# A change to a kernel

A Trainium2 kernel in raw Bass. Each change is traced through the code before it is run; then its result is given, and at the end why.

## The inputs

The reference program's inputs, by name, type and shape:

~~~text
x: float32 [1250, 512]
src: int32 [21250]
dst: int32 [21250]
edge_attr_64: float32 [21250, 64]
L0_gnn_W1: float32 [1088, 512]
L0_gnn_b1: float32 [512]
L0_gnn_W2: float32 [512, 512]
L0_gnn_b2: float32 [512]
L0_gnn_W3: float32 [1024, 512]
L0_gnn_b3: float32 [512]
L0_gnn_W4: float32 [512, 512]
L0_gnn_b4: float32 [512]
L0_gnn_gamma: float32 [512]
L0_gnn_beta: float32 [512]
L1_gnn_W_l: float32 [512, 512]
L1_gnn_b_l: float32 [512]
L1_gnn_W_r: float32 [512, 512]
L1_gnn_gamma: float32 [512]
L1_gnn_beta: float32 [512]
L2_gnn_W1: float32 [512, 512]
L2_gnn_b1: float32 [512]
L2_gnn_W2: float32 [512, 512]
L2_gnn_b2: float32 [512]
L3_gnn_W1: float32 [512, 512]
L3_gnn_b1: float32 [512]
L3_gnn_W2: float32 [512, 512]
L3_gnn_b2: float32 [512]
~~~

## The kernel

This version passes the check below. Parts that the changes do not touch are left out, as marked.

~~~python
import concourse.bass as bass
from concourse import mybir
from contextlib import ExitStack
F32 = mybir.dt.float32
F32R = mybir.dt.float32r
F16 = mybir.dt.float16
I32 = mybir.dt.int32
ACT = mybir.ActivationFunctionType
ALU = mybir.AluOpType
AX = mybir.AxisListType
P = 128
N = 1250
D = 512
KD = D // P
E = 21250
ED = 64
R = -(-N // P)
NP = R * P
LASTR = N - (R - 1) * P
TE = 4
# ... lines 21 to 23 left out
LASTE = E - (NB - 1) * BE
PADE = 1 << 20
DROWS = NP + P
W = 42
NQ = 3
NC = 427
WQ = W * NQ
MAXPASS = -(-N // W)
FAR = 4096.0
PER_W = (1 << 16) // W + 1
# ... lines 34 to 40 stand in the diff
    def __init__(self, k, lead, half, it2=None, total=NB):
        self.k, self.it2, self.total = k, it2, total
        self.lead, self.half = lead, half
    def at(self, off):
        return Blk(self.k + off, self.lead, self.half, self.it2, self.total)
    def real(self):
        assert self.it2 is None or self.k >= 0
        return self.it2 is not None or 0 <= self.k < self.total
    def count(self, per, part=None):
        return self.lead * per + (self.k * per + (per if part is None else part))
    def slot_count(self, per):
        return self.half * per + (self.k // 2 + 1) * per
# ... lines 53 to 55 left out
    def number(self):
        return self.k if self.it2 is None else self.it2 + self.k
FIRST_STEP, LOOP_FROM, LOOP_TO, LAST_STEP = -3, 6, NB - 5, NB + 2
assert (LOOP_TO - LOOP_FROM + 1) % 2 == 0
def steps(eng, p, body):
# ... lines 61 to 63 left out
    with eng.Fori(0, (LOOP_TO - LOOP_FROM + 1) // 2) as it:
        it2 = eng.snap(it * 2)
        lead2, half2 = eng.snap(lead + it2), eng.snap(half + it)
        for u in range(2):
            body(Blk(LOOP_FROM + u, lead2, half2, it2))
# ... lines 69 to 74 left out
def cols(r, n=D):
    return bass.ds(r * n, n)
def gnn(nc, x, src, dst, eaT, w0a, w0b, w0c, b01, w02, b02, w03, b03, w04, b04, g0, be0,
        w1l, b1l, w1r, g1, be1, w21, b21, w22, b22, w31, b31, w32, b32, out):
    top = ExitStack()
    with top:
        def sb(name, shape, dt=F32, ctx=top):
            return ctx.enter_context(nc.sbuf_tensor(name, shape, dt))
        def pb(name, shape, ctx):
            return ctx.enter_context(nc.psum_tensor(name, shape, F32))
        def sem(name, ctx=top):
# ... lines 86 to 88 left out
        p_dram = dram("p_dram", [NP, D])
        q_dram = dram("q_dram", [NP, D])
        agg_dram = dram("agg_dram", [DROWS, D])
        adj_dram = dram("adj_dram", [DROWS, NQ * NC])
        adjT_dram = dram("adjT_dram", [R * P, NP])
        ident = sb("ident", [P, P])
        deg = sb("deg", [P, R])
        rdeg = sb("rdeg", [P, R])
        nrdeg = sb("nrdeg", [P, R])
        has = sb("has", [P, R])
        eps_col = sb("eps_col", [P, 1])
        half_pi = sb("half_pi", [P, 1])
        slow = sb("slow", [1, 1], I32)
# ... lines 102 to 121 left out
        X = sb("X", [P, R * D])
        U_hi, U_lo = sb("U_hi", [P, R * D], F32R), sb("U_lo", [P, R * D], F32R)
        w_raw = sb("w_raw_n", [P, 2 * KD, D])
        w_hi, w_lo = sb("w_hi_n", [P, 2 * KD, D], F32R), sb("w_lo_n", [P, 2 * KD, D], F32R)
# ... lines 126 to 128 left out
        Y = sb("Y", [P, R * D])
# ... lines 130 to 134 left out
def prepare(nc, sb, pb, prep_sem, ident, eps_col, half_pi, relT, srcT, qT, idx_all, base_f, base_i, npass, iota_src,
            w2_hi, w2_lo, wc_hi, wc_lo, b2, x, src, dst, w0a, w0b, w0c, b01, w02, b02, p_dram, q_dram, agg_dram, adj_dram):
    with ExitStack() as ctx:
# ... lines 138 to 144 left out
        w_raw, w2_raw = sb("w_raw", [P, 2 * KD, D], F32, ctx), sb("w2_raw", [P, KD, D], F32, ctx)
        wc_raw = sb("wc_raw", [P, D], F32, ctx)
        w_hi, w_lo = sb("w_hi", [P, 2 * KD, D], F32R, ctx), sb("w_lo", [P, 2 * KD, D], F32R, ctx)
# ... lines 148 to 160 left out
        w_in, x_in, p_out, q_out = ([prep_sem(f"prep_{n}{i}") for i in range(2)] for n in ("w_in", "x_in", "p_out", "q_out"))
# ... lines 162 to 317 left out
def edge_phase(nc, sb, pb, sem, sems_to_clear, ident, half_pi, relT, srcT, qT, idx_all, base_f, base_i, npass, iota_src,
               w2_hi, w2_lo, wc_hi, wc_lo, b2, p_dram, q_dram, agg_dram, adj_dram, eaT):
    HB = 2 * BE
    with ExitStack() as ctx:
# ... lines 322 to 338 left out
        ps_adj, ps_agg = pb("ps_adj", [P, D], ctx), pb("ps_agg", [P, D], ctx)
# ... lines 340 to 357 left out
        with nc.Block() as block:
# ... lines 359 to 376 left out
                def wait(s, v):
                    pool.wait_ge(s, v)
                    pool.sem_inc(turn, 1)
# ... lines 380 to 578 left out
            def _(pe):
                t = nc.tensor
                def first(b, f):
                    if b.real():
# ... lines 583 to 591 left out
                        for i, w in enumerate((wc_hi, wc_lo)):
                            last = t.matmul(out, w[:, f * P:(f + 1) * P], ea_parts[:, b.slot, :], start=False, stop=(i == 1))
                        last.then_inc(pre_ready, 1)
                def adjacency(b):
                    if b.real():
# ... lines 597 to 599 left out
                        for k in range(TE):
                            last = t.matmul(ps_adj[:, 0:NC], oh_win[:, b.slot, k, :], oh_src[:, b.slot, k, :], start=(k == 0), stop=(k == TE - 1))
                        last.then_inc(adj_ready, 1)
                def sums(b):
                    if b.real():
# ... lines 605 to 607 left out
                        for k in range(TE):
                            for i, m in enumerate((m_hi, m_lo)):
                                last = t.matmul(ps_agg[:, :], oh_winr[:, b.slot, k, :], m[:, cols(k)], start=(k == 0 and i == 0),
                                                stop=(k == TE - 1 and i == 1))
                        last.then_inc(agg_ready, 1)
                def second(b, c):
                    if b.real():
# ... lines 615 to 618 left out
                        elif b.at(-1).real():
                            pe.wait_ge(x2_evac, b.at(-1).count(TE, c + 3))
                        for k in range(KD):
                            e = slice(k * BE + c * P, k * BE + (c + 1) * P)
                            for i, (h, w) in enumerate(((hT_hi, w2_hi), (hT_hi, w2_lo), (hT_lo, w2_hi))):
                                last = t.matmul(ps_x2[c % 2][:, :], h[:, b.slot, e], w[:, k, :], start=(k == 0 and i == 0),
                                                stop=(k == KD - 1 and i == 2))
                        last.then_inc(x2_ready, 1)
# ... lines 627 to 638 left out
def tile_steps(eng, first, last, body, lo=2, hi=R - 3):
    for k in range(first, lo):
        body(Blk(k, 0, 0, total=R))
    with eng.Fori(0, (hi - lo + 1) // 2) as it:
        it2 = eng.snap(it * 2)
        for u in range(2):
            body(Blk(lo + u, it2, it, it2, total=R))
    for k in range(hi + 1, last + 1):
        body(Blk(k, 0, 0, total=R))
assert R % 2 == 0 and R >= 6
def three_products(nc, ps, a_hi, a_lo, w_hi, w_lo, first, last):
    for k in range(KD):
        for i, (a, w) in enumerate(((a_hi, w_hi), (a_hi, w_lo), (a_lo, w_hi))):
            ins = nc.tensor.matmul(ps[:, :], a[:, k * P:(k + 1) * P], w[:, k, :], start=(first and k == 0 and i == 0),
                                   stop=(last and k == KD - 1 and i == 2))
    return ins
def bcast(vec):
    return vec.rearrange("(a d) -> a d", a=1).to_broadcast([P, D])
def by_slices(w):
    return w.rearrange("(k p) d -> p k d", p=P)
def split_weights_hi(a, act, w_in, w_raw, w_hi, w_hi_ready, loads=1, halves=(0, 1)):
    for i in halves:
        act.wait_ge(w_in[i], 16 * loads)
        a.copy(w_hi[:, i * KD:(i + 1) * KD, :], w_raw[:, i * KD:(i + 1) * KD, :]).then_inc(w_hi_ready, 1)
def split_weights_lo(v, dve_, w_raw, w_hi, w_lo, w_hi_ready, w_lo_ready, halves=(0, 1), before=0):
    for n, i in enumerate(halves):
        c = slice(i * KD, (i + 1) * KD)
        dve_.wait_ge(w_hi_ready, before + n + 1)
        v.tensor_tensor(w_lo[:, c, :], w_raw[:, c, :], w_hi[:, c, :].bitcast(F32), ALU.subtract).then_inc(w_lo_ready, 1)
def first_layer(nc, sb, pb, sem, ident, half_pi, eps_col, X, U_hi, U_lo, Z, w_raw, w_hi, w_lo, x, deg, rdeg, nrdeg, has, slow,
                agg_dram, adj_dram, adjT_dram, w03, b03, w04, b04, g0, be0, w_next, w_next_in, adjT, adj_first):
    with ExitStack() as ctx:
        b3, b4 = sb("b3", [P, D], F32, ctx), sb("b4", [P, D], F32, ctx)
        rows = [sb(f"n0_{n}", [P, 2, D], F32, ctx) for n in ("xs", "ag")]
        T_hi = [sb(f"n0_T_hi{i}", [P, 2, D], F32R, ctx) for i in range(2)]
        T_lo = [sb(f"n0_T_lo{i}", [P, 2, D], F32R, ctx) for i in range(2)]
        adj_in, adjT_sb = sb("adj_in", [P, 2, NP], F32, ctx), sb("adjT_sb", [P, 2, NP], F32, ctx)
# ... lines 676 to 704 stand in the diff
        with nc.Block() as block:
            @block.sync
            def _(sp):
                def step(s):
                    b = s.at(2)
                    if b.real():
                        if b.at(-2).real():
                            sp.wait_ge(T_ready, b.at(-2).count(2))
                        sp.dma_start(rows[0][:, b.slot, :], x[bass.ds(b.number() * P, P), :]).then_inc(row_in[b.slot], 16)
                        sp.dma_start(rows[1][:, b.slot, :], agg_dram[bass.ds(b.number() * P, P), :]).then_inc(row_in[b.slot], 16)
                        if b.at(-2).real():
                            sp.wait_ge(aT_ready, b.at(-2).count(1))
                            sp.wait_ge(d_ready, b.at(-2).count(1))
                        sp.dma_start(adj_in[:, b.slot, :], adj_dram[bass.ds(b.number() * P, P), 0:NP]).then_inc(a_in[b.slot], 16)
                    if s.real():
                        sp.dma_start(X[:, cols(s.number())], x[bass.ds(s.number() * P, P), :]).then_inc(x_in, 16)
# ... lines 721 to 739 stand in the diff
                for i in range(2):
# ... lines 741 to 746 stand in the diff
                        if b.at(-2).real():
                            act.wait_ge(z_out, b.at(-2).count(1))
                        for i in range(2):
                            if s.it2 is None and s.k == -1:
# ... lines 751 to 756 stand in the diff
                        act.sem_inc(turn, 1)
                        a.activation(TH[:, cols(b.number())], Z[:, cols(b.number())], ACT.Sigmoid, scale=-1.0).then_inc(sig, 1)
                        act.wait_ge(sig, b.count(1))
                        act.sem_inc(turn, 1)
                        a.activation(TH[:, cols(b.number())], TH[:, cols(b.number())], ACT.Arctan).then_inc(atan, 1)
                    if s.real():
                        if s.at(-2).real():
# ... lines 764 to 804 stand in the diff
                def wait(s, v):
# ... lines 806 to 845 stand in the diff
                            dve_.wait_ge(c_in, 32)
                        dve_.wait_ge(z_out, b.count(1))
                        v.tensor_tensor(Z[:, cols(b.number())], ps_out[:, :], b3[:, :], ALU.add).then_inc(z_ready, 1)
                    b = s.at(1)
                    if b.real():
                        for i in range(2):
                            if s.it2 is None and s.k == -1:
                                split_weights_lo(v, dve_, w_raw, w_hi, w_lo, w_hi_ready, w_lo_ready, (i,), i)
                            dve_.wait_ge(hi_ready, b.count(2, i + 1))
                            v.tensor_tensor(T_lo[i][:, b.slot, :], ps_T[i][b.slot][:, :], T_hi[i][:, b.slot, :].bitcast(F32),
                                            ALU.subtract).then_inc(lo_ready, 1)
                    if s.real():
                        dve_.wait_ge(a_in[s.slot], s.slot_count(16))
# ... lines 859 to 946 stand in the diff
                        for i in range(2):
                            for k in range(KD):
                                last = t.transpose(ps_T[i][b.slot][:, k * P:(k + 1) * P], rows[i][:, b.slot, k * P:(k + 1) * P], ident[:, :])
                            last.then_inc(T_ready, 1)
                def step(s):
                    first = s.it2 is None and s.k == 0
                    if not first:
                        turn_both(s.at(1))
                    if s.real():
                        pe.wait_ge(a_in[s.slot], s.slot_count(16))
                        if s.at(-1).real():
                            pe.wait_ge(aT_evac, s.at(-1).count(1))
                        for k in range(R):
                            last = t.transpose(ps_adj[:, k * P:(k + 1) * P], adj_in[:, s.slot, k * P:(k + 1) * P], ident[:, :])
                        last.then_inc(aT_ready, 1)
                        if s.at(-1).real():
                            pe.wait_ge(z_ready, s.at(-1).count(1))
                        for i in range(2):
                            if first:
                                pe.wait_ge(w_lo_ready, i + 1)
# ... lines 967 to 1012 stand in the diff
    "bn_dve", "dg_ready", "sh_dg_ready", "sc_out", "tsc_ready", "tbe_ready", "act_ready", "xb_ready", "xk_ready",
    "y_part", "y_ready", "st_ready", "mv_ready", "sd_ready", "rs_ready", "x_new", "stored", "keep_ready", "wsum", "turn",
    *(f"a_in{r}" for r in range(2, R)))
def graph_layers(nc, sb, pb, sems, ident, eps_col, X, U_hi, U_lo, Y, w_raw, w_hi, w_lo, rdeg, nrdeg, has, slow,
                 adjT, adj_first, adjT_dram, w_in, b1l, g1, be1, w21, b21, w22, b22, w31, b31, w32, b32, out):
    with ExitStack() as ctx:
        adjT_rest = sb("adjT_rest", [P, R - 2, NP], F32, ctx)
        xT_hi, xT_lo = sb("xT_hi_n", [P, 2, D], F32R, ctx), sb("xT_lo_n", [P, 2, D], F32R, ctx)
        y, tmp, t_be = (sb(n, [P, 2, D], F32, ctx) for n in ("y_n", "tmp_n", "t_be"))
        vec = [sb(f"vec{i}", [P, D], F32, ctx) for i in range(3)]
# ... lines 1023 to 1026 left out
        st, mv = sb("st_n", [P, 2, 6], F32, ctx), sb("mv_n", [P, 2, 2], F32, ctx)
        sd, rs = sb("sd_n", [P, 2], F32, ctx), sb("rs_n", [P, 2], F32, ctx)
        keep = sb("keep", [P, R], F32, ctx)
        ps_m, ps_T, ps_a, ps_b = ([pb(f"ps_{n}{u}", [P, D], ctx) for u in range(2)] for n in ("sum", "turn", "u", "own"))
        ps_yT = [ps_a[1], ps_b[1]]
        (v_in, v_sum, g_in, raw_in0, raw_in1, split_hi, split_lo, ones_ready, m_out, T_ready, xhi_ready, xlo_ready, u_out, r_out,
         uhi_ready, ulo_ready, r_kept, ya_ready, yb_ready, yT_ready, yst_ready, agg_c, sd_c_ready, bn_dve, dg_ready, sh_dg_ready,
         sc_out, tsc_ready, tbe_ready, act_ready, xb_ready, xk_ready, y_part, y_ready, st_ready, mv_ready, sd_ready,
         rs_ready, x_new, stored, keep_ready, wsum, turn, *a_in) = sems
        def no(layer, r):
            return (layer - 1) * R + r
# ... lines 1038 to 1044 stand in the diff
                for t, b in ((vec[0], b1l), (vec[1], b21), (vec[2], b22)):
                    sp.dma_start(t[:, :], bcast(b)).then_inc(v_in, 16)
                for r in range(2, R):
                    sp.dma_start(adjT_rest[:, r - 2, :], adjT_dram[r * P:(r + 1) * P, :]).then_inc(a_in[r - 2], 16)
                    if r == 3:
                        sp.dma_start(slot_w(w_raw, 0), by_slices(w22)).then_inc(raw_in0, 16)
                        for t, b in ((gcol, g1), (bcol, be1)):
                            sp.dma_start(t[:, :], b.rearrange("(k p) -> p k", p=P), allow_slow_non_contiguous=True).then_inc(g_in, 16)
                sp.wait_ge(split_lo, 1)
                sp.dma_start(slot_w(w_raw, 1), by_slices(w21)).then_inc(raw_in1, 16)
                sp.wait_ge(split_lo, 2)
                sp.dma_start(slot_w(w_raw, 0), by_slices(w32)).then_inc(raw_in0, 16)
                sp.wait_ge(split_lo, 3)
                sp.dma_start(slot_w(w_raw, 1), by_slices(w31)).then_inc(raw_in1, 16)
# ... lines 1059 to 1061 left out
                for r in range(R):
                    sp.wait_ge(x_new, no(3, r) + 1)
                    n = P if r < R - 1 else LASTR
                    sp.dma_start(out[r * P:r * P + n, :], X[0:n, cols(r)]).then_inc(stored, 16)
                sp.wait_ge(stored, 16 * R)
            @block.scalar
            def _(act):
                a = nc.scalar
                def high(layer, r):
# ... lines 1071 to 1073 left out
                    act.wait_ge(T_ready, n + 1)
                    a.copy(xT_hi[:, n % 2, :], ps_T[n % 2][:, :]).then_inc(xhi_ready, 1)
                def u_high(layer, r):
                    act.wait_ge(u_out, un(layer, r) + 1)
                    a.copy(U_hi[:, cols(r)], ps_a[r % 2][:, :]).then_inc(uhi_ready, 1)
                def deviation(n):
                    act.wait_ge(mv_ready, n + 1)
                    a.activation(sd[:, n % 2:n % 2 + 1], mv[:, n % 2, 1:2], ACT.Sqrt, bias=eps_col[:, :]).then_inc(sd_ready, 1)
                def weights(i):
                    a.copy(slot_w(w_hi, i), slot_w(w_raw, i)).then_inc(split_hi, 1)
# ... lines 1084 to 1095 left out
                a.activation(sd_c[:, :], mv_c[:, :, 1], ACT.Sqrt, bias=eps_col[:, :]).then_inc(sd_c_ready, 1)
                act.wait_ge(bn_dve, 4)
                act.sem_inc(turn, 1)
                for k in range(KD):
                    a.activation(tmp[:, 1, k * P:(k + 1) * P], ident[:, :], ACT.Identity, scale=sh_c[:, k:k + 1]).then_inc(sh_dg_ready, 1)
                def own_kept(r):
                    act.wait_ge(r_out, no(2, r) + 1)
                    a.copy(Y[:, cols(r)], ps_b[r % 2][:, :]).then_inc(r_kept, 1)
# ... lines 1104 to 1134 left out
            def _(pool):
                g = nc.gpsimd
                def wait(s, v):
                    pool.wait_ge(s, v)
                    pool.sem_inc(turn, 1)
# ... lines 1140 to 1150 left out
            def _(dve_):
                v = nc.vector
                def low(layer, r):
# ... lines 1154 to 1171 left out
                def reciprocal(n):
                    dve_.wait_ge(sd_ready, n + 1)
                    v.reciprocal(rs[:, n % 2:n % 2 + 1], sd[:, n % 2:n % 2 + 1]).then_inc(rs_ready, 1)
# ... lines 1175 to 1434 left out
~~~

## The check

Each version is built for the chip and then run in the instruction-level simulator with its race detector on. The run must end, and the outputs must be finite and agree with the reference within bounds. A version can fail by a data race, a semaphore race, a deadlock, NaN or inf, wrong values, a read of memory that it has not written, or a refusal by the build. The simulator fills memory that was never written with NaN and refuses most reads of bytes that still belong to an earlier tile.

## Change 1, to the kernel above

~~~diff
--- before.py
+++ after.py
@@ -34,7 +34,7 @@
 assert all(i * PER_W >> 16 == i // W for i in range(N))
 assert WQ <= P <= NC and NP <= NQ * NC
 EXACT = 4096
-SIN_TILES = (2, 6)
+SIN_FIRST = 6
 EPS = 1e-5
 HALF_PI = 1.5707963267948966
 class Blk:
@@ -676,29 +676,31 @@
         TH = sb("TH", [P, R * D], F32, ctx)
         adj_flat, adjT_flat = (t[:, :, :].rearrange("p u n -> p (u n)") for t in (adj_in, adjT_sb))
         us, y_out = rows
-        y_in, y_sc, gam, bet = (adjT_flat[:, cols(i)] for i in range(4))
-        xn = [t[:, cols(4)] for t in (adj_flat, adjT_flat)]
-        xb4, xbet = (adj_flat[:, i * D:(i + 2) * D].rearrange("p (u d) -> p u d", d=D) for i in (0, 2))
+        y_in, y_sc = (adjT_flat[:, cols(i)] for i in range(2))
+        xb4, xbet = (a[:, i * D:(i + 2) * D].rearrange("p (u d) -> p u d", d=D) for a, i in ((adj_flat, 0), (adjT_flat, 3)))
+        gam, bet = adj_flat[:, cols(2)], adj_flat[:, cols(4)]
         st = [sb(f"n0_st{i}", [P, 6], F32, ctx) for i in range(2)]
-        mv = [sb(f"n0_mv{i}", [P, 2], F32, ctx) for i in range(2)]
-        sd = [sb(f"n0_sd{i}", [P, 1], F32, ctx) for i in range(2)]
-        rs = [sb(f"n0_rs{i}", [P, 1], F32, ctx) for i in range(2)]
-        nmr = sb("n0_nmr", [P, 1], F32, ctx)
+        mv = [sb(f"n0_mv{i}", [P, 2, 2], F32, ctx) for i in range(2)]
+        sd = [sb(f"n0_sd{i}", [P, 2], F32, ctx) for i in range(2)]
+        rs = [sb(f"n0_rs{i}", [P, 2], F32, ctx) for i in range(2)]
+        nmr = sb("n0_nmr", [P, 2], F32, ctx)
         mdeg, mdeg1, gt = sb("mdeg", [P, 1], F32, ctx), sb("mdeg1", [1, 1], F32, ctx), sb("gt", [1, 1], F32, ctx)
         ps_T = [[pb(f"n0_ps_T{i}{u}", [P, D], ctx) for u in range(2)] for i in range(2)]
-        ps_adj, ps_out = pb("n0_ps_adj", [P, NP], ctx), pb("n0_ps_out", [P, D], ctx)
-        ps_y, ps_nT, ps_n = [ps_out, ps_T[1][0]], [ps_T[1][1], ps_adj[:, 0:D]], ps_adj[:, D:2 * D]
+        ps_adj3, ps_out = pb("n0_ps_adj", [P, 3 * D], ctx), pb("n0_ps_out", [P, D], ctx)
+        ps_adj = ps_adj3[:, 0:NP]
+        ps_y, ps_nT = [ps_T[1][0], ps_out], [ps_T[1][1], ps_adj3[:, 0:D]]
+        ps_n = [ps_adj3[:, D:2 * D], ps_adj3[:, 2 * D:3 * D]]
         row_in = [sem(f"n0_row_in{u}") for u in range(2)]
         a_in = [sem(f"n0_a_in{u}") for u in range(2)]
         aT_out = [sem(f"n0_aT_out{u}") for u in range(2)]
         st_ready, mv_ready, sd_ready, rs_ready = ([sem(f"n0_{n}{i}") for i in range(2)] for n in (
             "st_ready", "mv_ready", "sd_ready", "rs_ready"))
         w_in = [sem(f"n0_w_in{i}") for i in range(2)]
-        (x_in, w4_in, c_in, gb_in, w_hi_ready, w_lo_ready, T_ready, hi_ready, lo_ready, z_out, z_ready, sig, atan, t_ready,
+        (w3a_used, w4_hi, w4_lo, wn_hi, wn_lo, x_in, w4_in, c_in, gb_in, w_hi_ready, w_lo_ready, T_ready, hi_ready, lo_ready, z_out, z_ready, sig, atan, t_ready,
          aT_ready, aT_evac, d_ready, c_dve, deg_tr, us_ready, xb_ready, xe_ready, u_T, u_hi, u_lo, y_ready, y_used, sc_ready,
          res_ready, co_ready, x_new, xlo_ready, turn) = [
             sem("n0_" + n) for n in (
-                "x_in", "w4_in", "c_in", "gb_in", "w_hi_ready", "w_lo_ready", "T_ready", "hi_ready", "lo_ready", "z_out", "z_ready",
+                "w3a_used", "w4_hi", "w4_lo", "wn_hi", "wn_lo", "x_in", "w4_in", "c_in", "gb_in", "w_hi_ready", "w_lo_ready", "T_ready", "hi_ready", "lo_ready", "z_out", "z_ready",
                 "sig", "atan", "t_ready", "aT_ready", "aT_evac", "d_ready", "c_dve", "deg_tr", "us_ready", "xb_ready",
                 "xe_ready", "u_T", "u_hi", "u_lo", "y_ready", "y_used", "sc_ready", "res_ready", "co_ready", "x_new",
                 "xlo_ready", "turn")]
@@ -721,19 +723,13 @@
                         sp.wait_ge(aT_evac, s.count(1))
                         sp.dma_start(adjT_dram[bass.ds(s.number() * P, P), :], adjT_sb[:, s.slot, :]).then_inc(aT_out[s.slot], 16)
                 tile_steps(sp, -2, R - 1, step)
-                for u in range(2):
-                    sp.wait_ge(aT_out[u], 16 * (R // 2))
+                sp.wait_ge(d_ready, R)
                 for t, b in ((gam, g0), (bet, be0)):
                     sp.dma_start(t, bcast(b)).then_inc(gb_in, 16)
                 for u in range(2):
+                    sp.wait_ge(aT_out[u], 16 * (R // 2))
+                for u in range(2):
                     sp.dma_start(adjT[:, u, :], adjT_dram[u * P:(u + 1) * P, :]).then_inc(adj_first[u], 16)
-                def x_new_load(s):
-                    if s.at(-2).real():
-                        sp.wait_ge(T_ready, s.at(-2).count(1) + 2 * R)
-                        sp.sem_inc(turn, 1)
-                    sp.wait_ge(x_new, s.count(1))
-                    sp.dma_start(xn[s.slot], X[:, cols(s.number())]).then_inc(row_in[s.slot], 16)
-                tile_steps(sp, 0, R - 1, x_new_load)
             @block.scalar
             def _(act):
                 a = nc.scalar
@@ -741,6 +737,15 @@
                     act.dma_start(w_raw[:, i * KD:(i + 1) * KD, :], by_slices(w03[i * D:(i + 1) * D, :])).then_inc(w_in[i], 16)
                 for t, b in ((b3, b03), (b4, b04)):
                     act.dma_start(t[:, :], bcast(b)).then_inc(c_in, 16)
+                def sine(r0, r1):
+                    c = slice(r0 * D, r1 * D)
+                    act.wait_ge(atan, r1)
+                    a.activation(TH[:, c], TH[:, c], ACT.Sin, scale=-2.0, bias=half_pi[:, :]).then_inc(t_ready, 1)
+                def turned_high(r):
+                    if r >= 2:
+                        act.wait_ge(y_ready, r - 1)
+                    act.wait_ge(u_T, r + 1)
+                    a.copy(T_hi[0][:, r % 2, :], ps_T[0][r % 2][:, :]).then_inc(u_hi, 1)
                 def step(s):
                     b = s.at(1)
                     if b.real():
@@ -751,6 +756,12 @@
                                 split_weights_hi(a, act, w_in, w_raw, w_hi, w_hi_ready, halves=(i,))
                             act.wait_ge(T_ready, b.count(2, i + 1))
                             a.copy(T_hi[i][:, b.slot, :], ps_T[i][b.slot][:, :]).then_inc(hi_ready, 1)
+                    if s.it2 is None and s.k == R:
+                        act.wait_ge(w4_in, 16)
+                        act.wait_ge(w3a_used, 1)
+                        for k in range(KD):
+                            a.copy(w_hi[:, k, :], w_raw[:, k, :]).then_inc(w4_hi, 1)
+                        turned_high(0)
                     b = s.at(-1)
                     if b.real():
                         act.wait_ge(z_ready, b.count(1))
@@ -764,41 +775,36 @@
                             act.wait_ge(aT_out[s.slot], s.at(-2).slot_count(16))
                         act.wait_ge(aT_ready, s.count(1))
                         a.copy(adjT_sb[:, s.slot, :], ps_adj[:, :]).then_inc(aT_evac, 1)
+                    if s.it2 is None and s.k == R - 2:
+                        sine(0, SIN_FIRST)
                 tile_steps(act, -1, R, step)
-                act.wait_ge(atan, R)
-                for r0, r1 in zip((0, *SIN_TILES), (*SIN_TILES, R)):
-                    c = slice(r0 * D, r1 * D)
-                    a.activation(TH[:, c], TH[:, c], ACT.Sin, scale=-2.0, bias=half_pi[:, :]).then_inc(t_ready, 1)
-                def step2(s):
-                    b = s.at(1)
-                    if b.real():
-                        if b.at(-2).real():
-                            act.wait_ge(y_ready, b.at(-2).count(1))
-                        act.wait_ge(u_T, b.count(1))
-                        a.copy(T_hi[0][:, b.slot, :], ps_T[0][b.slot][:, :]).then_inc(u_hi, 1)
-                    if s.it2 is None and s.k == 0:
-                        act.wait_ge(w_lo_ready, 3)
-                        act.wait_ge(w_next_in[0], 16)
-                        a.copy(w_hi[:, 0:KD, :], w_raw[:, 0:KD, :]).then_inc(w_hi_ready, 1)
-                    b = s.at(-3)
-                    if b.real():
-                        act.wait_ge(co_ready, b.count(1))
+                turned_high(1)
+                sine(SIN_FIRST, R)
+                act.wait_ge(w_next_in[0], 16)
+                act.wait_ge(z_out, R)
+                for s in range(0, R + 4):
+                    if s >= 4:
+                        act.wait_ge(z_out, R + s - 3)
                         act.sem_inc(turn, 1)
-                        a.activation(X[:, cols(b.number())], y_out[:, b.slot, :], ACT.Identity, scale=rs[1][:, :], bias=nmr[:, :]).then_inc(x_new, 1)
-                    for j, b in enumerate((s.at(-1), s.at(-2))):
-                        if b.real():
-                            act.wait_ge(mv_ready[j], b.count(1))
-                            a.activation(sd[j][:, :], mv[j][:, 1:2], ACT.Sqrt, bias=eps_col[:, :]).then_inc(sd_ready[j], 1)
-                    n = s.at(-4)
-                    if n.real():
-                        act.wait_ge(T_ready, n.count(1) + 2 * R)
-                        a.copy(T_hi[1][:, n.slot, :], ps_nT[n.slot][:, :]).then_inc(hi_ready, 1)
-                    n = s.at(-5)
-                    if n.real():
-                        act.wait_ge(z_out, n.count(1) + R)
+                        a.copy(U_hi[:, cols(s - 4)], ps_n[s % 2]).then_inc(z_ready, 1)
+                    if 3 <= s < R + 3:
+                        act.wait_ge(T_ready, 2 * R + s - 2)
+                        a.copy(T_hi[1][:, (s - 3) % 2, :], ps_nT[(s - 3) % 2][:, :]).then_inc(hi_ready, 1)
+                    if 1 <= s < R - 1:
+                        turned_high(s + 1)
+                    c = s - 1
+                    if 0 <= c < R:
+                        act.wait_ge(mv_ready[1], c + 1)
+                        a.activation(sd[1][:, c % 2:c % 2 + 1], mv[1][:, c % 2, 1:2], ACT.Sqrt, bias=eps_col[:, :]).then_inc(sd_ready[1], 1)
+                        act.wait_ge(co_ready, c + 1)
                         act.sem_inc(turn, 1)
-                        a.copy(U_hi[:, cols(n.number())], ps_n).then_inc(z_ready, 1)
-                tile_steps(act, -1, R + 4, step2, 5, R - 2)
+                        a.activation(X[:, cols(c)], y_out[:, c % 2, :], ACT.Identity, scale=rs[1][:, c % 2:c % 2 + 1],
+                                     bias=nmr[:, c % 2:c % 2 + 1]).then_inc(x_new, 1)
+                    if s < KD:
+                        a.copy(w_hi[:, KD + s, :], w_raw[:, KD + s, :]).then_inc(wn_hi, 1)
+                    if s < R:
+                        act.wait_ge(mv_ready[0], s + 1)
+                        a.activation(sd[0][:, s % 2:s % 2 + 1], mv[0][:, s % 2, 1:2], ACT.Sqrt, bias=eps_col[:, :]).then_inc(sd_ready[0], 1)
             @block.gpsimd
             def _(pool):
                 g = nc.gpsimd
@@ -806,40 +812,54 @@
                     pool.wait_ge(s, v)
                     pool.sem_inc(turn, 1)
                 wait(w_lo_ready, 2)
-                g.dma_start(w_raw[:, KD:, :], by_slices(w04)).then_inc(w4_in, 16)
-                g.dma_start(w_raw[:, 0:KD, :], by_slices(w_next[0])).then_inc(w_next_in[0], 16)
+                g.dma_start(w_raw[:, 0:KD, :], by_slices(w04)).then_inc(w4_in, 16)
+                g.dma_start(w_raw[:, KD:, :], by_slices(w_next[0])).then_inc(w_next_in[0], 16)
                 wait(c_in, 32)
                 wait(x_in, 16 * R)
                 wait(T_ready, 2 * R)
+                def u_of(r):
+                    if r >= 2:
+                        wait(u_T, r - 1)
+                    if r in (0, SIN_FIRST):
+                        wait(t_ready, 1 if r == 0 else 2)
+                    g.tensor_tensor(us[:, r % 2, :], Z[:, cols(r)], TH[:, cols(r)], ALU.mult).then_inc(us_ready, 1)
+                def with_b4(r):
+                    if r >= 2:
+                        wait(y_used, r - 1)
+                    g.tensor_tensor(xb4[:, r % 2, :], X[:, cols(r)], b4[:, :], ALU.add).then_inc(xb_ready, 1)
+                def with_beta(r):
+                    if r >= 2:
+                        wait(res_ready, r - 1)
+                    g.tensor_tensor(xbet[:, r % 2, :], X[:, cols(r)], bet[:, :], ALU.add).then_inc(xe_ready, 1)
+                u_of(0)
+                u_of(1)
                 wait(aT_ready, R)
                 wait(d_ready, R)
-                def step2(s):
-                    if s.it2 is None and s.k == 0:
-                        wait(w_lo_ready, 3)
-                        g.dma_start(w_raw[:, KD:, :], by_slices(w_next[1])).then_inc(w_next_in[1], 16)
+                with_b4(0)
+                for s in range(R):
+                    if s + 1 < R:
+                        with_b4(s + 1)
+                    if s == 0:
                         wait(gb_in, 32)
-                    b = s.at(2)
-                    if b.real():
-                        if b.at(-2).real():
-                            wait(u_T, b.at(-2).count(1))
-                        if b.k in (0, *SIN_TILES):
-                            wait(t_ready, (0, *SIN_TILES).index(b.k) + 1)
-                        g.tensor_tensor(us[:, b.slot, :], Z[:, cols(b.number())], TH[:, cols(b.number())], ALU.mult).then_inc(us_ready, 1)
-                    b = s.at(1)
-                    if b.real():
-                        if b.at(-2).real():
-                            wait(y_used, b.at(-2).count(1))
-                        g.tensor_tensor(xb4[:, b.slot, :], X[:, cols(b.number())], b4[:, :], ALU.add).then_inc(xb_ready, 1)
-                    b = s
-                    if b.real():
-                        if b.at(-2).real():
-                            wait(res_ready, b.at(-2).count(1))
-                        g.tensor_tensor(xbet[:, b.slot, :], X[:, cols(b.number())], bet[:, :], ALU.add).then_inc(xe_ready, 1)
-                tile_steps(pool, -2, R - 1, step2, 4)
+                        wait(aT_out[1], 16 * (R // 2))
+                    with_beta(s)
+                    if s + 2 < R:
+                        u_of(s + 2)
+                    if s == 1:
+                        wait(w4_lo, KD)
+                        g.dma_start(w_raw[:, 0:KD, :], by_slices(w_next[1])).then_inc(w_next_in[1], 16)
             @block.vector
             def _(dve_):
                 v = nc.vector
+                def turned_low(r):
+                    dve_.wait_ge(u_hi, r + 1)
+                    v.tensor_tensor(T_lo[0][:, r % 2, :], ps_T[0][r % 2][:, :], T_hi[0][:, r % 2, :].bitcast(F32), ALU.subtract).then_inc(u_lo, 1)
                 def step(s):
+                    if s.it2 is None and s.k == R:
+                        for k in range(KD):
+                            dve_.wait_ge(w4_hi, k + 1)
+                            v.tensor_tensor(w_lo[:, k, :], w_raw[:, k, :], w_hi[:, k, :].bitcast(F32), ALU.subtract).then_inc(w4_lo, 1)
+                        turned_low(0)
                     b = s.at(-1)
                     if b.real():
                         if b.it2 is None and b.k == 0:
@@ -859,88 +879,96 @@
                         dve_.sem_inc(turn, 1)
                         v.tensor_reduce(deg[:, bass.ds(s.number(), 1)], adj_in[:, s.slot, :], AX.X, ALU.add).then_inc(d_ready, 1)
                 tile_steps(dve_, -1, R, step)
-                dve_.wait_ge(z_out, R)
-                dve_.wait_ge(w4_in, 16)
-                v.tensor_copy(w_hi[:, KD:, :], w_raw[:, KD:, :]).then_inc(w_hi_ready, 1)
-                v.wait_ge(d_ready, R)
-                v.tensor_reduce(mdeg[:, :], deg[:, :], AX.X, ALU.max).then_inc(deg_tr, 1)
-                v.tensor_scalar(has[:, :], deg[:, :], 0.0, None, ALU.is_gt)
-                v.tensor_scalar(rdeg[:, :], deg[:, :], 1.0, None, ALU.max).then_inc(c_dve, 1)
-                dve_.wait_ge(w_hi_ready, 3)
-                v.tensor_tensor(w_lo[:, KD:, :], w_raw[:, KD:, :], w_hi[:, KD:, :].bitcast(F32), ALU.subtract).then_inc(w_lo_ready, 1)
-                dve_.wait_ge(c_dve, 1)
-                v.reciprocal(rdeg[:, :], rdeg[:, :]).then_inc(c_dve, 1)
-                dve_.wait_ge(c_dve, 2)
-                v.tensor_scalar(nrdeg[:, :], rdeg[:, :], -1.0, None, ALU.mult)
-                dve_.wait_ge(deg_tr, 2)
-                v.tensor_reduce(mdeg1[:, :], ps_adj[0:1, 0:P], AX.X, ALU.max).then_inc(deg_tr, 1)
-                dve_.wait_ge(deg_tr, 3)
-                v.tensor_scalar(gt[:, :], mdeg1[:, :], float(EXACT), None, ALU.is_gt).then_inc(c_dve, 1)
-                dve_.wait_ge(c_dve, 3)
-                v.tensor_copy(slow[:, :], gt[:, :]).then_inc(c_dve, 1)
-                def step2(s):
-                    nxt, inner, scaled, res, new = s.at(1), s.at(-1), s.at(-2), s.at(-3), s.at(-5)
-                    if s.it2 is None and s.k == 1:
-                        split_weights_lo(v, dve_, w_raw, w_hi, w_lo, w_hi_ready, w_lo_ready, (0,), 3)
-                    if new.real():
-                        dve_.wait_ge(hi_ready, new.count(1) + 2 * R)
-                        v.tensor_tensor(T_lo[1][:, new.slot, :], ps_nT[new.slot][:, :], T_hi[1][:, new.slot, :].bitcast(F32),
+                turned_low(1)
+                def degrees(part):
+                    if part == 0:
+                        dve_.wait_ge(d_ready, R)
+                        v.tensor_reduce(mdeg[:, :], deg[:, :], AX.X, ALU.max).then_inc(deg_tr, 1)
+                        v.tensor_scalar(has[:, :], deg[:, :], 0.0, None, ALU.is_gt)
+                        v.tensor_scalar(rdeg[:, :], deg[:, :], 1.0, None, ALU.max).then_inc(c_dve, 1)
+                        dve_.wait_ge(c_dve, 1)
+                        v.reciprocal(rdeg[:, :], rdeg[:, :]).then_inc(c_dve, 1)
+                    elif part == 1:
+                        dve_.wait_ge(c_dve, 2)
+                        v.tensor_scalar(nrdeg[:, :], rdeg[:, :], -1.0, None, ALU.mult)
+                        dve_.wait_ge(deg_tr, 2)
+                        v.tensor_reduce(mdeg1[:, :], ps_adj[0:1, 0:P], AX.X, ALU.max).then_inc(deg_tr, 1)
+                    elif part == 2:
+                        dve_.wait_ge(deg_tr, 3)
+                        v.tensor_scalar(gt[:, :], mdeg1[:, :], float(EXACT), None, ALU.is_gt).then_inc(c_dve, 1)
+                    else:
+                        dve_.wait_ge(c_dve, 3)
+                        v.tensor_copy(slow[:, :], gt[:, :]).then_inc(c_dve, 1)
+                dve_.wait_ge(aT_out[0], 16 * (R // 2))
+                dve_.wait_ge(gb_in, 32)
+                for s in range(0, R + 5):
+                    if s < KD:
+                        dve_.wait_ge(wn_hi, s + 1)
+                        v.tensor_tensor(w_lo[:, KD + s, :], w_raw[:, KD + s, :], w_hi[:, KD + s, :].bitcast(F32), ALU.subtract).then_inc(wn_lo, 1)
+                    c, e, f = s - 1, s - 3, s - 4
+                    i = c % 2
+                    if 0 <= c < R:
+                        dve_.wait_ge(sd_ready[0], c + 1)
+                        v.reciprocal(rs[0][:, i:i + 1], sd[0][:, i:i + 1]).then_inc(rs_ready[0], 1)
+                        dve_.wait_ge(y_used, c + 1)
+                        if c >= 1:
+                            dve_.wait_ge(res_ready, c)
+                        v.scalar_tensor_tensor(y_sc[:, :], y_in[:, :], mv[0][:, i, 0:1], gam[:, :], ALU.subtract, ALU.mult).then_inc(sc_ready, 1)
+                    if 0 <= e < R:
+                        dve_.wait_ge(hi_ready, 2 * R + e + 1)
+                        v.tensor_tensor(T_lo[1][:, e % 2, :], ps_nT[e % 2][:, :], T_hi[1][:, e % 2, :].bitcast(F32),
                                         ALU.subtract).then_inc(lo_ready, 1)
-                    if nxt.real():
-                        dve_.wait_ge(u_hi, nxt.count(1))
-                        v.tensor_tensor(T_lo[0][:, nxt.slot, :], ps_T[0][nxt.slot][:, :], T_hi[0][:, nxt.slot, :].bitcast(F32),
-                                        ALU.subtract).then_inc(u_lo, 1)
-                    if res.real():
-                        dve_.wait_ge(sd_ready[1], res.count(1))
-                        if res.at(-1).real():
-                            dve_.wait_ge(x_new, res.at(-1).count(1))
-                        v.reciprocal(rs[1][:, :], sd[1][:, :]).then_inc(rs_ready[1], 1)
-                    if scaled.real():
-                        dve_.wait_ge(sd_ready[0], scaled.count(1))
-                        v.reciprocal(rs[0][:, :], sd[0][:, :]).then_inc(rs_ready[0], 1)
-                        if scaled.at(-1).real():
-                            dve_.wait_ge(res_ready, scaled.at(-1).count(1))
-                        v.scalar_tensor_tensor(y_sc[:, :], y_in[:, :], mv[0][:, 0:1], gam[:, :], ALU.subtract, ALU.mult).then_inc(sc_ready, 1)
-                    if res.real():
-                        dve_.wait_ge(rs_ready[1], res.count(1))
-                        v.scalar_tensor_tensor(nmr[:, :], mv[1][:, 0:1], -1.0, rs[1][:, :], ALU.mult, ALU.mult).then_inc(co_ready, 1)
-                    if inner.real():
-                        dve_.wait_ge(y_ready, inner.count(1))
-                        dve_.wait_ge(xb_ready, inner.count(1))
-                        if inner.at(-1).real():
-                            dve_.wait_ge(sc_ready, inner.at(-1).count(1))
-                        v.tensor_tensor(y_in[:, :], ps_y[inner.slot][:, :], xb4[:, inner.slot, :], ALU.add).then_inc(y_used, 1)
-                    if scaled.real():
-                        dve_.wait_ge(rs_ready[0], scaled.count(1))
-                        dve_.wait_ge(sc_ready, scaled.count(1))
-                        dve_.wait_ge(xe_ready, scaled.count(1))
-                        v.scalar_tensor_tensor(y_out[:, scaled.slot, :], y_sc[:, :], rs[0][:, :], xbet[:, scaled.slot, :],
-                                               ALU.mult, ALU.add).then_inc(res_ready, 1)
-                    if inner.real():
-                        dve_.wait_ge(y_used, inner.count(1))
+                    if 0 <= c < R:
+                        dve_.wait_ge(rs_ready[0], c + 1)
+                        dve_.wait_ge(sc_ready, c + 1)
+                        dve_.wait_ge(xe_ready, c + 1)
+                        if c >= 2:
+                            dve_.wait_ge(x_new, c - 1)
+                        v.scalar_tensor_tensor(y_out[:, i, :], y_sc[:, :], rs[0][:, i:i + 1], xbet[:, i, :], ALU.mult, ALU.add).then_inc(res_ready, 1)
+                    if 1 <= s < R - 1:
+                        turned_low(s + 1)
+                    if 0 <= c < R:
+                        dve_.wait_ge(res_ready, c + 1)
+                        if c >= 1:
+                            dve_.wait_ge(mv_ready[1], c)
+                        v.bn_stats(st[1][:, :], y_out[:, i, :]).then_inc(st_ready[1], 1)
+                    if 0 <= f < R:
+                        dve_.wait_ge(z_ready, R + f + 1)
+                        v.tensor_tensor(U_lo[:, cols(f)], ps_n[f % 2], U_hi[:, cols(f)].bitcast(F32), ALU.subtract).then_inc(xlo_ready, 1)
+                    if 0 <= c < R:
+                        dve_.wait_ge(st_ready[1], c + 1)
+                        if c >= 2:
+                            dve_.wait_ge(co_ready, c - 1)
+                        dve_.sem_inc(turn, 1)
+                        v.bn_aggr(mv[1][:, i, :], st[1][:, :]).then_inc(mv_ready[1], 1)
+                    if s < KD:
+                        degrees(s)
+                    if 0 <= c < R:
+                        dve_.wait_ge(sd_ready[1], c + 1)
+                        v.reciprocal(rs[1][:, i:i + 1], sd[1][:, i:i + 1]).then_inc(rs_ready[1], 1)
+                        dve_.wait_ge(rs_ready[1], c + 1)
+                        v.scalar_tensor_tensor(nmr[:, i:i + 1], mv[1][:, i, 0:1], -1.0, rs[1][:, i:i + 1], ALU.mult, ALU.mult).then_inc(co_ready, 1)
+                    if s < R:
+                        dve_.wait_ge(y_ready, s + 1)
+                        dve_.wait_ge(xb_ready, s + 1)
+                        if s >= 1:
+                            dve_.wait_ge(sc_ready, s)
+                        v.tensor_tensor(y_in[:, :], ps_y[s % 2][:, :], xb4[:, s % 2, :], ALU.add).then_inc(y_used, 1)
+                        dve_.wait_ge(y_used, s + 1)
+                        if s >= 1:
+                            dve_.wait_ge(mv_ready[0], s)
                         v.bn_stats(st[0][:, :], y_in[:, :]).then_inc(st_ready[0], 1)
-                    if scaled.real():
-                        dve_.wait_ge(res_ready, scaled.count(1))
-                        v.bn_stats(st[1][:, :], y_out[:, scaled.slot, :]).then_inc(st_ready[1], 1)
-                    if inner.real():
-                        dve_.wait_ge(st_ready[0], inner.count(1))
+                        dve_.wait_ge(st_ready[0], s + 1)
                         dve_.sem_inc(turn, 1)
-                        v.bn_aggr(mv[0][:, :], st[0][:, :]).then_inc(mv_ready[0], 1)
-                    if scaled.real():
-                        dve_.wait_ge(st_ready[1], scaled.count(1))
-                        if res.real():
-                            dve_.wait_ge(co_ready, res.count(1))
-                        dve_.sem_inc(turn, 1)
-                        v.bn_aggr(mv[1][:, :], st[1][:, :]).then_inc(mv_ready[1], 1)
-                    low = s.at(-6)
-                    if low.real():
-                        dve_.wait_ge(z_ready, low.count(1) + R)
-                        v.tensor_tensor(U_lo[:, cols(low.number())], ps_n, U_hi[:, cols(low.number())].bitcast(F32), ALU.subtract).then_inc(xlo_ready, 1)
-                dve_.wait_ge(gb_in, 32)
-                tile_steps(dve_, -1, R + 5, step2, 7, R - 2)
+                        v.bn_aggr(mv[0][:, s % 2, :], st[0][:, :]).then_inc(mv_ready[0], 1)
             @block.tensor
             def _(pe):
                 t = nc.tensor
+                def turn_u(r):
+                    pe.wait_ge(us_ready, r + 1)
+                    for k in range(KD):
+                        last = t.transpose(ps_T[0][r % 2][:, k * P:(k + 1) * P], us[:, r % 2, k * P:(k + 1) * P], ident[:, :])
+                    last.then_inc(u_T, 1)
                 def turn_both(b):
                     if b.real():
                         pe.wait_ge(row_in[b.slot], b.slot_count(32))
@@ -967,46 +995,46 @@
                             pe.wait_ge(lo_ready, s.count(2, i + 1))
                             last = three_products(nc, ps_out, T_hi[i][:, s.slot, :], T_lo[i][:, s.slot, :], w_hi[:, i * KD:(i + 1) * KD, :],
                                                   w_lo[:, i * KD:(i + 1) * KD, :], i == 0, i == 1)
+                            if i == 0 and s.it2 is None and s.k == R - 1:
+                                last.then_inc(w3a_used, 1)
+                                turn_u(0)
                         last.then_inc(z_out, 1)
                     if first:
                         turn_both(s.at(1))
                 tile_steps(pe, -1, R - 1, step)
-                pe.wait_ge(deg_tr, 1)
-                pe.wait_ge(aT_evac, R)
-                t.transpose(ps_adj[0:1, 0:P], mdeg[:, :], ident[:, :]).then_inc(deg_tr, 1)
-                pe.wait_ge(z_ready, R)
-                def step2(s):
-                    b = s.at(1)
-                    if b.real():
-                        pe.wait_ge(us_ready, b.count(1))
+                for s in range(0, R + 3):
+                    n = s - 3
+                    if n >= 0:
+                        pe.wait_ge(x_new, n + 1)
+                        if n == 1:
+                            pe.wait_ge(deg_tr, 3)
                         for k in range(KD):
-                            last = t.transpose(ps_T[0][b.slot][:, k * P:(k + 1) * P], us[:, b.slot, k * P:(k + 1) * P], ident[:, :])
-                        last.then_inc(u_T, 1)
-                    if s.real():
-                        if s.it2 is None and s.k == 0:
-                            pe.wait_ge(w_lo_ready, 3)
-                        if s.at(-2).real():
-                            pe.wait_ge(y_used, s.at(-2).count(1))
-                        pe.wait_ge(u_lo, s.count(1))
-                        three_products(nc, ps_y[s.slot], T_hi[0][:, s.slot, :], T_lo[0][:, s.slot, :], w_hi[:, KD:, :], w_lo[:, KD:, :],
+                            last = t.transpose(ps_nT[n % 2][:, k * P:(k + 1) * P], X[:, n * D + k * P:n * D + (k + 1) * P], ident[:, :])
+                        last.then_inc(T_ready, 1)
+                    if s + 1 < R:
+                        turn_u(s + 1)
+                    if s < R:
+                        pe.wait_ge(u_lo, s + 1)
+                        if s == 0:
+                            pe.wait_ge(w4_lo, KD)
+                        if s == 1:
+                            pe.wait_ge(z_ready, R)
+                        if s >= 2:
+                            pe.wait_ge(y_used, s - 1)
+                        three_products(nc, ps_y[s % 2], T_hi[0][:, s % 2, :], T_lo[0][:, s % 2, :], w_hi[:, 0:KD, :], w_lo[:, 0:KD, :],
                                        True, True).then_inc(y_ready, 1)
-                    n = s.at(-4)
-                    if n.real():
-                        pe.wait_ge(row_in[n.slot], n.slot_count(16) + 32 * (R // 2))
-                        for k in range(KD):
-                            last = t.transpose(ps_nT[n.slot][:, k * P:(k + 1) * P], xn[n.slot][:, k * P:(k + 1) * P], ident[:, :])
-                        last.then_inc(T_ready, 1)
-                    if s.it2 is None and s.k == 4:
-                        pe.wait_ge(w_lo_ready, 4)
-                    n = s.at(-5)
-                    if n.real():
-                        if n.at(-1).real():
-                            pe.wait_ge(xlo_ready, n.at(-1).count(1))
-                        pe.wait_ge(lo_ready, n.count(1) + 2 * R)
-                        three_products(nc, ps_n, T_hi[1][:, n.slot, :], T_lo[1][:, n.slot, :], w_hi[:, 0:KD, :], w_lo[:, 0:KD, :],
+                    if s == 0:
+                        pe.wait_ge(deg_tr, 1)
+                        pe.wait_ge(aT_evac, R)
+                        t.transpose(ps_adj[0:1, 0:P], mdeg[:, :], ident[:, :]).then_inc(deg_tr, 1)
+                    if n >= 0:
+                        if n == 0:
+                            pe.wait_ge(wn_lo, KD)
+                        if n >= 2:
+                            pe.wait_ge(xlo_ready, n - 1)
+                        pe.wait_ge(lo_ready, 2 * R + n + 1)
+                        three_products(nc, ps_n[n % 2], T_hi[1][:, n % 2, :], T_lo[1][:, n % 2, :], w_hi[:, KD:, :], w_lo[:, KD:, :],
                                        True, True).then_inc(z_out, 1)
-                pe.wait_ge(deg_tr, 3)
-                tile_steps(pe, -1, R + 4, step2, 7, R - 2)
 GRAPH_SEMS = (
     "v_in", "v_sum", "g_in", "raw_in0", "raw_in1", "split_hi", "split_lo", "ones_ready", "m_out", "T_ready", "xhi_ready", "xlo_ready",
     "u_out", "r_out", "uhi_ready", "ulo_ready", "r_kept", "ya_ready", "yb_ready", "yT_ready", "yst_ready", "agg_c", "sd_c_ready",
@@ -1038,7 +1066,7 @@
         def un(layer, r):
             return (layer - 2) * R + r
         def slot_w(t, i):
-            return t[:, i * KD:(i + 1) * KD, :]
+            return t[:, (1 - i) * KD:(2 - i) * KD, :]
         with nc.Block() as block:
             @block.sync
             def _(sp):
~~~

### Trace

**Step 1. Hunks in diff order.**
- `SIN_TILES` becomes `SIN_FIRST = 6`.
- Buffers: `gam`, `bet` and `xb4` lie in `adj_in`. `y_in`, `y_sc` and `xbet` lie in `adjT_sb`. `xn` goes; `mv`, `sd`, `rs` and `nmr` get two slots.
- PSUM: `ps_adj3` is three banks; `ps_y`, `ps_nT` and `ps_n` are remapped. Five semaphores are added: `w3a_used`, `w4_hi`, `w4_lo`, `wn_hi`, `wn_lo`.
- sync: gamma and beta load after `d_ready`; the `x_new_load` loop is removed.
- scalar: `sine`, `turned_high`, w4 splitting at step R, and a new unrolled loop for s = 0..R+3.
- gpsimd: w04 goes to `w_raw[:, 0:KD]`, w_next[0] to `KD:`, and a new loop follows.
- vector: w4 low parts at step R, `degrees(part)`, and a new loop for s = 0..R+4.
- tensor: `turn_u(0)` sits inside step R-1; a new loop runs for s = 0..R+2.
- `slot_w` swaps the halves.

**Step 2. Space and aliases.** R = 10, NP = 1280, D = 512. Each flat view has 2560 columns, slot 0 being 0..1279 and slot 1 being 1280..2559. `xb4` takes 0..1023, `gam` 1024..1535 and `bet` 2048..2559 of `adj_flat`. `y_in` and `y_sc` take 0..1023 and `xbet` 1536..2559 of `adjT_flat`. Nothing overlaps. PSUM is 4 banks for `ps_T`, 3 for `ps_adj3` and 1 for `ps_out`, which is 8, the number the Trainium skill's PSUM page gives. Each `ps_n` and `ps_nT` piece is one whole bank.

**Step 3. Are `gam` and `bet` loaded over live adjacency rows?** sync waits `d_ready` ≥ 10 for the vector reads. Its last `tile_steps` trip waited `aT_evac` ≥ 10, which implies PE's transposes out of `adj_in`. Pool waits `aT_ready` and `d_ready` ≥ R before `xb4`. `xbet` lies in slot 1, behind `wait(aT_out[1], 80)`; `y_in` and `y_sc` lie in slot 0, behind `dve_.wait_ge(aT_out[0], 16 * (R // 2))`. These writes are ordered.

**Step 4. Tail of the first half: can it block?** The scalar step at k = 8 has arctan for tiles 0..7 issued, so `sine(0, 6)` with `atan` ≥ 6 passes and `t_ready` = 1. Pool passes `T_ready` ≥ 20 and `t_ready` ≥ 1, then `us_ready` = 1. PE at k = 9 needs `z_ready` ≥ 9 (vector step 9) and `lo_ready` ≥ 19 (vector step 8). It increments `w3a_used`, then `turn_u(0)` gives `u_T` = 1. Scalar at k = 10 waits `w4_in` ≥ 16 and `w3a_used` ≥ 1, raises `w4_hi` to 4, and `turned_high(0)` gives `u_hi` = 1. Vector at k = 10 waits `w4_hi` 1..4 and `u_hi` 1, then `z_out` ≥ 10. PE's second half needs only `lo_ready` ≥ 20, which is met. The tail runs through.

**Step 5. Are the weights overwritten too early there?** `w_hi[:, 0:KD]` is read by the i = 0 products. `w3a_used` is attached to the last of those, and matmuls complete in program order by the TensorE page. The `w_lo` half follows through `w4_hi`. `T_hi[0]` slots 0 and 1 are free at the same point. The open group in `ps_out` is untouched by `turn_u(0)`, which writes the bank of `ps_T[0][0]`. This is safe.

**Step 6. Entry to the new loops.** `turned_high(1)` needs `u_T` ≥ 2, given by PE's s = 0 `turn_u(1)` with `us_ready` = 2 from `u_of(1)`. `sine(6, 10)` has `atan` = 10. Scalar then waits `w_next_in[0]` ≥ 16 and `z_out` ≥ 10, both reachable. Vector passes `turned_low(1)`, `aT_out[0]` and `gb_in` ≥ 32.

**Step 7. Trip s = 0.** Scalar has c = -1, so it goes to the `wn_hi` copy: `wn_hi` = 1. It then waits `mv_ready[0]` ≥ 1. Vector waits `wn_hi` ≥ 1, does `w_lo[:, 4]` (`wn_lo` = 1), then `degrees(0)`. It waits `y_ready` ≥ 1 and `xb_ready` ≥ 1, and ends with `mv_ready[0]` = 1. PE issues the product of tile 0 before its `deg_tr` wait, so `y_ready` arrives. Scalar then gives `sd_ready[0]` = 1. The trip completes.

**Step 8. Trip s = 1, scalar.** In order: `turned_high(2)` waits `y_ready` ≥ 1 and `u_T` ≥ 3, which are reachable (pool trip 0 issues `u_of(2)`, PE trip 1 turns it). Then c = 0, and the code is `act.wait_ge(mv_ready[1], c + 1)`, that is `mv_ready[1]` ≥ 1. Only later, after `co_ready` ≥ 1 and the `x_new` activation, comes `if s < KD: a.copy(w_hi[:, KD + s, :], ...).then_inc(wn_hi, 1)`, which would make `wn_hi` = 2.

**Step 9. Trip s = 1, vector.** The first line of the trip is `dve_.wait_ge(wn_hi, s + 1)`, that is `wn_hi` ≥ 2. The only increment of `mv_ready[1]` is `v.bn_aggr(mv[1][:, i, :], st[1][:, :]).then_inc(mv_ready[1], 1)`, under `0 <= c < R`. With c = s - 1 it first occurs in this same trip, after that wait. Trip 0 had c = -1 and did not issue it.

Does anything else raise either semaphore? `wn_hi` is new in this diff and is incremented only by the scalar line. `mv_ready[1]` is an `n0_` semaphore of this function, incremented only by that `bn_aggr`. The lines of the scalar and vector blocks between the hunks precede the new loops. They hold no such increment, and the layer norm that feeds it lies in the replaced code.

The cycle is closed: scalar waits `mv_ready[1]` ≥ 1 ahead of its second `wn_hi` increment, and vector waits `wn_hi` ≥ 2 ahead of its first `mv_ready[1]` increment. The Trainium skill describes ScalarE and VectorE queues as strict FIFO, so neither later instruction can overtake its wait.

**Step 10. Remaining places, briefly.** `ps_nT[1]` is bank 0 of `ps_adj3`, and PE waits `deg_tr` ≥ 3 before n = 1. `ps_out` as `ps_y[1]` is guarded by `z_ready` ≥ 10 at s = 1. `ps_n` slots are guarded by `xlo_ready` ≥ n - 1. `slot_w(t, 0)` gives `KD:2KD`, where w_next[0] now lands, and slot 1 gives `0:KD`, where w_next[1] lands. Any direct uses of `w_raw` in `graph_layers` would lie in left-out lines. The new operands are plain slices of legal memories for their engines: Pool touches only SBUF, and each vector instruction has at most one PSUM input.

**Step 11. Weighing.** Up to trip 1 of the new loops no unordered access was found. At trip 1 scalar and vector wait on each other on every schedule, whatever the data or timing. PE can go on only a little: its trip 3 needs `x_new` ≥ 1, which never comes. The forecast is a run that does not end, with vector held at `wn_hi` ≥ 2 and scalar at `mv_ready[1]` ≥ 1.

Verdict before the run: it deadlocks (chance of passing: 2 in 100).

### Result

The version deadlocked.

~~~text
DeadlockException: Deadlock detected!
simulate(): machine quiescent with 9 timeline(s) still parked — deadlock:
  Core 0: DVE waits for ACT, ACT waits for DVE.
  The program has branches, so an instruction said to be still to come may never run.
  Core 0: DVE is stuck at I-7106 (TensorTensor, kernel.py:907): n0_wn_hi (Sem188) is 1 and must be >= 2. ACT I-6723 (TensorCopy, kernel.py:804) would add 1, but comes 3 instructions after I-6719, where ACT is stuck; 2 more instructions would add to it.
  Core 0: ACT is stuck at I-6719 (Activation, kernel.py:798): n0_mv_ready1 (Sem178) is 0 and must be >= 1. DVE I-7121 (BNStatsAggregate, kernel.py:943) would add 1, but comes 8 instructions after I-7106, where DVE is stuck; 9 more instructions would add to it.
  Core 0: PL is stuck at I-6901 (EventSemaphore, just before kernel.py:829): n0_y_used (Sem216) is 1 and must be >= 2. DVE I-7133 (TensorTensor, kernel.py:956) would add 1, but comes 14 instructions after I-7106, where DVE is stuck; 8 more instructions would add to it.
  Core 0: SP is stuck at I-8187 (EventSemaphore, just before kernel.py:1074): barrier_Pool_Activation_PE_DVE_SP_release (Sem97) is 0 and must be >= 1. PL I-8190 (EventSemaphore, just before kernel.py:1168) would add 4, but comes 46 instructions after I-6901, where PL is stuck; 1 more instruction w
~~~

## Trying a fix

Steps 8 and 9 found this fault: DVE's stop at n0_wn_hi (1, needs 2) and ACT's at n0_mv_ready1 (0, needs 1) are their two waits; PL is held behind DVE. The repair raises wn_hi before ACT's mv_ready[1] wait; the copy needs nothing later.

~~~diff
--- before.py
+++ after.py
@@ -784,4 +784,6 @@
                 act.wait_ge(z_out, R)
                 for s in range(0, R + 4):
+                    if s < KD:
+                        a.copy(w_hi[:, KD + s, :], w_raw[:, KD + s, :]).then_inc(wn_hi, 1)
                     if s >= 4:
                         act.wait_ge(z_out, R + s - 3)
@@ -801,6 +803,4 @@
                         a.activation(X[:, cols(c)], y_out[:, c % 2, :], ACT.Identity, scale=rs[1][:, c % 2:c % 2 + 1],
                                      bias=nmr[:, c % 2:c % 2 + 1]).then_inc(x_new, 1)
-                    if s < KD:
-                        a.copy(w_hi[:, KD + s, :], w_raw[:, KD + s, :]).then_inc(wn_hi, 1)
                     if s < R:
                         act.wait_ge(mv_ready[0], s + 1)
~~~

Each scalar trip now opens with the copy that the vector trip opens by awaiting. The copies still follow `w_next_in[0]` ≥ 16 and `z_out` ≥ 10, so they overwrite nothing in use, and every count stays. The other waits of trip s fall in the same order on scalar and vector, except that vector awaits `z_ready` only after `hi_ready` and `u_hi`, which closes no cycle, and PE and Pool look back to earlier trips or earlier points. The remaining risk is a second fault in later trips or in left-out uses of the swapped weight halves. Chance of passing: 84 in 100.

The patched version passed the check.

The run confirms that the cycle is gone and shows no second fault; the patched version was not run on a chip. The patch cures the fault: it moves one copy ahead of waits it does not need, adds no wait and gives up no part of the change. The forecast's "Each scalar trip now opens with the copy" holds only for trips 0 to 3, by `if s < KD`. The vector's low split, moved behind its `co_ready` increment in the same trip, would break this cycle too (not run).

## Why change 1 failed

A wait can be met only if the instruction that raises its semaphore is not itself behind a wait on what follows. That comes from the code's order plus the Trainium skill's statement that ScalarE and VectorE queues are strict FIFO. Before the change one copy of the whole half stood at scalar's `s.k == 0`, ahead of its first `mv_ready` wait. The skill's hang guide lists unsatisfiable semaphore waits as a cause, so a chip would hang too (not run).

The trace in hindsight. Steps 8 and 9 decided it.

Step 11 puts PE's stop too late: "its trip 3 needs `x_new` ≥ 1" is given as PE's stopping point. By the code PE stops in trip 2 at `pe.wait_ge(u_lo, s + 1)`, value 3, because `turned_low(2)` stands in vector's trip 1 behind the stuck wait; `u_lo` stays 2. The message as printed does not show PE.

Step 9's claim that nothing else raises `mv_ready[1]` is supported by the message: the DVE instruction it names plus 9 more match the ten `bn_aggr` of the loop. The failing run also settles that the tail of step 4 and trip 0 of step 7 run through. The pass of the patched version bears out what step 10 says of the later trips, as far as the check reaches.

To carry over. When work is spread over the trips of hand-interleaved loops on two in-order engines, write out each engine's waits and increments in order for the first trips and for each trip at which a guard changes, and check that neither waits for something that the other issues only behind a wait on what the first issues after its own wait.
